# A change to a kernel

A Trainium2 kernel in raw Bass. Each change is traced through the code before it is run; then its result is given, and at the end why.

## The inputs

From the reference program:

~~~python
kernel_name = 'mk_macaron_d1_jaxref_r4_7565a8'
_drawn_inputs = setup_inputs
def setup_inputs(seed: int=0):
    np.random.seed(seed)
    _w = jnp.asarray
    def _L0_attn_setup():
        import jax, jax.numpy as jnp
        import numpy as np
        B, T, C, H = (2, 512, 256, 16)
        key = jax.random.key(seed)
        ks = jax.random.split(key, 6)
        x = jax.random.normal(ks[0], (B, T, C), dtype=jnp.float32)
        wq = jax.random.normal(ks[1], (C, H * 3), dtype=jnp.float32) * C ** (-0.5)
        wk = jax.random.normal(ks[2], (C, H * 3), dtype=jnp.float32) * C ** (-0.5)
        wv = jax.random.normal(ks[3], (C, C), dtype=jnp.float32) * C ** (-0.5)
        wo = jax.random.normal(ks[4], (C, C), dtype=jnp.float32) * C ** (-0.5)
        dirs = jax.random.normal(ks[5], (H, 3), dtype=jnp.float32)
        head_dirs = dirs / jnp.linalg.norm(dirs, axis=1, keepdims=True)
        scale = jnp.full((1,), 1.0 / np.sqrt(3.0), dtype=jnp.float32)
        return {'x': x, 'wq': wq, 'wk': wk, 'wv': wv, 'wo': wo, 'head_dirs': head_dirs, 'scale': scale}
    _L0_attn_in = _L0_attn_setup()
    def _L0_ffn_setup():
        import jax, jax.numpy as jnp
        import numpy as np
        DIM = 256
        HIDDEN = 768
        SCALE = 1.0 / 127.0
        def _dequant(w_int, dtype):
            return w_int.astype(dtype) * jnp.asarray(SCALE, dtype)
        key = jax.random.key(seed)
        k_x, k_g, k_u, k_d = jax.random.split(key, 4)
        x = jax.random.normal(k_x, (4, 512, DIM), dtype=jnp.float32)
        w_gate = jax.random.randint(k_g, (HIDDEN, DIM), -127, 128, dtype=jnp.int32)
        w_up = jax.random.randint(k_u, (HIDDEN, DIM), -127, 128, dtype=jnp.int32)
        w_down = jax.random.randint(k_d, (DIM, HIDDEN), -127, 128, dtype=jnp.int32)
        return {'x': x, 'w_gate': w_gate, 'w_up': w_up, 'w_down': w_down}
    _L0_ffn_in = _L0_ffn_setup()
    _d = {'L0_attn_x': _L0_attn_in['x'], 'L0_attn_wq': _L0_attn_in['wq'], 'L0_attn_wk': _L0_attn_in['wk'], 'L0_attn_wv': _L0_attn_in['wv'], 'L0_attn_wo': _L0_attn_in['wo'], 'L0_attn_head_dirs': _L0_attn_in['head_dirs'], 'L0_attn_scale': _L0_attn_in['scale'], 'L0_ffn_w_gate': _L0_ffn_in['w_gate'], 'L0_ffn_w_up': _L0_ffn_in['w_up'], 'L0_ffn_w_down': _L0_ffn_in['w_down']}
    _x0 = _d['L0_attn_x']
    _d['L0_attn_x'] = jax.random.normal(jax.random.fold_in(jax.random.key(seed), 1), (8, 1024, 256), dtype=_x0.dtype)
    del _x0
    return _d
def setup_inputs(seed=0):
    import zlib
    import numpy as np
    out = dict(_drawn_inputs(seed))
    spreads = {}
    factors = {'L0_attn_wq': 8.0,
     'L0_attn_wk': 8.0,
     'L0_attn_wv': 8.0,
     'L0_attn_wo': 8.0,
     'L0_attn_head_dirs': 8.0}
    for name, (base, spread) in spreads.items():
        noise = np.random.default_rng([zlib.crc32(name.encode()), seed]).standard_normal(out[name].shape)
        drawn = base * np.exp(spread * noise) if base else spread * noise
        out[name] = jnp.asarray(drawn.astype(out[name].dtype))
    for name, factor in factors.items():
        out[name] = (out[name] * factor).astype(out[name].dtype)
    return out
~~~

## The kernel

This version passes the check below. Parts that the changes do not touch are left out, as marked.

~~~python
import math
from contextlib import ExitStack
import concourse.bass as bass
from concourse import mybir
F32 = mybir.dt.float32
F32R = mybir.dt.float32r
BF16 = mybir.dt.bfloat16
I32 = mybir.dt.int32
ALU = mybir.AluOpType
ACT = mybir.ActivationFunctionType
AX_X = mybir.AxisListType.X
P = 128
CHUNK = 512
TPC = CHUNK // P
EPS = 1e-5
W_SCALE = 1.0 / 127.0
EXACT_MAX = 2048.0
MASKED = -1.0e30
SBUF_BASE = 16512
KEPT = 6528
LATE_INVERSE, LATE_PRODUCTS, LATE_OUTPUTS, LATE_ADDS = (0, 4), ((0, 2), (1, 0)), ((0, 4), (1, 1)), ((0, 5), (1, 2))
class Buffers:
    pass
class Layout:
    def __init__(self, nc, offset):
        self.nc, self.offset = nc, offset
    def skip(self, size):
        self.offset += size
        return self.offset - size
    def sb(self, name, shape, dt):
        size = math.prod(shape[1:]) * (2 if dt == BF16 else 4)
        at = self.skip((size + 31) // 32 * 32)
        return self.nc.alloc_sbuf_tensor_at(name, shape, dt, offset=at)
def ffn_buffers(nc, ctx, g, tag, lay, x_hi, x_lo, xn, w_lo, h_hi, h_lo):
    f = Buffers()
    f.tag = tag
# ... lines 37 to 43 left out
    def sem(name):
        return ctx.enter_context(nc.semaphore(f"{tag}_{name}"))
    f.int_loaded = [sem(f"int_loaded{n}") for n in range(3)]
# ... lines 47 to 50 left out
    f.xn_done, f.xt_done, f.xhi_done, f.xlo_done = (sem(n) for n in ("xn_done", "xt_done", "xhi_done", "xlo_done"))
# ... lines 52 to 56 left out
def ffn_stage(nc, ctx, g, f, w_gate, w_up, w_down, x_in, x_out, hooks):
    C = w_gate.shape[0]
    HID = w_gate.shape[1]
    KC = C // P
    MH = HID // P
    T = g.x.shape[1]
    NCH = T // TPC
    OUT_SCALE = 0.5 * W_SCALE * W_SCALE
# ... lines 65 to 67 left out
    NW = KC * HID
    w_hi, w_lo, w_f32 = g.w_hi, f.w_lo, g.w_f32
    w_ints = (w_f32 if first_ffn else f.w_loaded)[:, :].bitcast(I32)
    gate_up, xt_ps, y_ps = g.gate_up, g.xt_ps, g.y_ps
    x_hi, x_lo, xn, h_hi, h_lo, act_sb, h_sb = f.x_hi, f.x_lo, f.xn, f.h_hi, f.h_lo, f.act_sb, f.h_sb
    stats, mv, var_eps, rstd = f.stats, f.mv, f.var_eps, f.rstd
    int_loaded, hi_done, f32_done, lo_done = f.int_loaded, f.hi_done, f.f32_done, f.lo_done
    x_loaded, stats_done, mv_done, vareps_done, rstd_done = (
        f.x_loaded, f.stats_done, f.mv_done, f.vareps_done, f.rstd_done)
    xn_done, xt_done, xhi_done, xlo_done = f.xn_done, f.xt_done, f.xhi_done, f.xlo_done
    gate_done, up_done, act_done, h_done = f.gate_done, f.up_done, f.act_done, f.h_done
    hhi_done, hlo_done, y_done, x_done, x_stored = f.hhi_done, f.hlo_done, f.y_done, f.x_done, f.x_stored
    max_done, above_done, sum_done = f.max_done, f.above_done, f.sum_done
    parts = [slice(n * NW, (n + 1) * NW) for n in range(3)]
    def view(w, n):
        k = KC if n < 2 else MH
        return w[:, n * NW:(n + 1) * NW].rearrange("p (k n) -> p k n", k=k)
    def tiles(c):
        return x[:, c * TPC:(c + 1) * TPC, :]
    def half(c, n):
        return x[:, c * TPC + 2 * n:c * TPC + 2 * n + 2, :]
    def tile(c, i):
        return x[:, c * TPC + i, :]
    def wait(eng, semaphore, value):
        if value > 0:
            eng.wait_ge(semaphore, value)
    block = ctx.enter_context(nc.Block())
    @block.sync
    def _(sp):
        def load_weight(n):
            w = (w_gate, w_up, w_down)[n]
            sp.dma_start(w_ints[:, parts[n]].rearrange("p (k n) -> p k n", k=w.shape[0] // P),
                         w.rearrange("(k p) n -> p k n", p=P)).then_inc(int_loaded[n], 16)
        if first_ffn:
            for c in range(NCH):
                wait(sp, x_loaded[c % 2], c // 2 * 16)
                sp.dma_start(tiles(c), x_in[:, c * TPC:(c + 1) * TPC, :]).then_inc(x_loaded[c % 2], 16)
                if c == 0:
                    for n in range(3):
                        load_weight(n)
        else:
            for n in range(3):
                load_weight(n)
        hooks.sync(sp)
        if x_out is not None:
            for c in range(NCH):
                sp.wait_ge(x_done, (c + 1) * 2)
                sp.dma_start(x_out[:, c * TPC:(c + 1) * TPC, :], tiles(c)).then_inc(x_stored[c % 2], 16)
            for p in range(2):
                sp.wait_ge(x_stored[p], NCH // 2 * 16)
    @block.gpsimd
    def _(pool):
        hook = hooks.gpsimd(pool)
        def rstd_of(c):
            pool.wait_ge(mv_done, c + 1 - made)
            nc.gpsimd.tensor_tensor(var_eps[:, :], mv[:, :, 1], g.eps[:, 0:TPC], ALU.add).then_inc(vareps_done, 1)
            pool.wait_ge(vareps_done, c + 1 - made)
            nc.gpsimd.tensor_tensor(rstd[:, :], var_eps[:, :], g.neg_half[:, 0:TPC],
                                    ALU.pow).then_inc(rstd_done, 1)
        def step(c):
            if c + 1 < NCH:
                rstd_of(c + 1)
            for m in range(MH):
                n = c * MH + m
                pool.wait_ge(h_done, n + 1)
                pool.wait_ge(hhi_done, n + 1)
                wait(pool, y_done, (c - 1) * 2)
                nc.gpsimd.tensor_tensor(h_lo[c % 2][:, m, :], h_sb[:, m % 3, :], h_hi[c % 2][:, m, :],
                                        ALU.subtract).then_inc(hlo_done, 1)
                hook(c, m)
        if first_ffn:
            pool.wait_ge(g.consts_done, g.N_CONSTS)
            rstd_of(0)
        pool.wait_ge(g.flag_done, 1)
        has_low = pool.value_load(g.flag[0:1, 0:1], min_val=0, max_val=1 << 30)
        with pool.If(has_low > 0):
            for n in range(3):
                if first_ffn:
                    pool.wait_ge(hi_done, n + 1)
                    source = w_f32
                else:
                    pool.wait_ge(int_loaded[n], 16)
                    nc.gpsimd.tensor_copy(f.w_loaded[:, parts[n]], w_ints[:, parts[n]]).then_inc(f32_done, 1)
                    pool.wait_ge(f32_done, n + 1)
                    source = f.w_loaded
                nc.gpsimd.tensor_tensor(w_lo[:, parts[n]], source[:, parts[n]], w_hi[:, parts[n]],
                                        ALU.subtract).then_inc(lo_done, 1)
        for c in range(NCH):
            step(c)
        hook(NCH, 0)
    @block.scalar
    def _(act):
        hook = hooks.scalar(act)
        def split_x(c):
            for kc in range(KC):
                act.wait_ge(xt_done, (c - made) * KC + kc + 1)
                nc.scalar.copy(x_hi[c % 2][:, kc, :], xt_ps[:, kc, :]).then_inc(xhi_done, 1)
        def step(c):
            def h_high(m):
                n = c * MH + m
                act.wait_ge(h_done, n + 1)
                wait(act, y_done, (c - 1) * 2)
                nc.scalar.copy(h_hi[c % 2][:, m, :], h_sb[:, m % 3, :]).then_inc(hhi_done, 1)
            for m in range(MH):
                n = c * MH + m
                act.wait_ge(gate_done, n + 1)
                wait(act, h_done, n - 2)
                nc.scalar.activation(act_sb[:, m % 3, :], gate_up[:, m % 2, 0, :], ACT.Silu,
                                     scale=W_SCALE).then_inc(act_done, 1)
                if m >= 1:
                    h_high(m - 1)
                if m == 4 and c + 1 < NCH:
                    split_x(c + 1)
                hook(c, m)
            h_high(MH - 1)
        def f32_weight(n):
            act.wait_ge(int_loaded[n], 16)
            nc.scalar.copy(w_f32[:, parts[n]], w_ints[:, parts[n]]).then_inc(f32_done, 1)
        def high_weight(n):
            act.wait_ge(f32_done, n + 1)
            nc.scalar.copy(w_hi[:, parts[n]], w_f32[:, parts[n]]).then_inc(hi_done, 1)
        if first_ffn:
            f32_weight(0)
            high_weight(0)
            f32_weight(1)
            f32_weight(2)
            split_x(0)
            high_weight(1)
            high_weight(2)
        hook(-1, 0)
        for c in range(NCH):
            step(c)
    @block.vector
    def _(dve):
        hook = hooks.vector(dve)
        def ln_stats(c):
            if first_ffn:
                dve.wait_ge(x_loaded[c % 2], c // 2 * 16 + 16)
            for i in range(TPC):
                last = nc.vector.bn_stats(stats[:, i, :], tile(c, i))
            last.then_inc(stats_done, 1)
        def ln_gather():
            for i in range(TPC):
                last = nc.vector.bn_aggr(mv[:, i, :], stats[:, i, :])
            last.then_inc(mv_done, 1)
        def ln_norm(c):
            dve.wait_ge(rstd_done, c + 1 - made)
            wait(dve, xt_done, (c - made) * KC)
            for i in range(TPC):
                last = nc.vector.tensor_scalar(xn[:, i, :], tile(c, i), mv[:, i, 0:1], rstd[:, i:i + 1],
                                               ALU.subtract, ALU.mult)
            last.then_inc(xn_done, 1)
        def split_x(c):
            for kc in range(KC):
                dve.wait_ge(xhi_done, (c - made) * KC + kc + 1)
                nc.vector.tensor_tensor(x_lo[c % 2][:, kc, :], xt_ps[:, kc, :], x_hi[c % 2][:, kc, :],
                                        ALU.subtract).then_inc(xlo_done, 1)
        def residual(c, n):
            dve.wait_ge(y_done, c * 2 + n + 1)
            nc.vector.scalar_tensor_tensor(out=half(c, n), in0=y_ps[:, n, :, :], scalar=OUT_SCALE,
                                           in1=half(c, n), op0=ALU.mult, op1=ALU.add).then_inc(x_done, 1)
        def step(c):
            def up(m):
                n = c * MH + m
                dve.wait_ge(act_done, n + 1)
                dve.wait_ge(up_done, n + 1)
                wait(dve, hlo_done, n - 2)
                nc.vector.tensor_tensor(h_sb[:, m % 3, :], act_sb[:, m % 3, :], gate_up[:, m % 2, 1, :],
                                        ALU.mult).then_inc(h_done, 1)
            for m in range(MH):
                if m == 0 and c + 1 < NCH:
                    ln_stats(c + 1)
# ... lines 240 to 251 left out
        def largest_integer(n):
            dve.wait_ge(f32_done, n + 1)
            nc.vector.tensor_reduce(g.int_max[:, n:n + 1], w_f32[:, parts[n]], AX_X, ALU.max,
                                    apply_absolute_value=True).then_inc(max_done, 1)
# ... lines 256 to 272 left out
    def _(pe):
        hook = hooks.tensor(pe)
        def transpose_x(c):
            pe.wait_ge(xn_done, c + 1 - made)
            wait(pe, xlo_done, c * KC)
            hooks.free_xt(pe, c)
            for kc in range(KC):
                for i in range(TPC):
                    last = nc.tensor.transpose(xt_ps[:, kc, i * P:(i + 1) * P],
                                               xn[:, i, kc * P:(kc + 1) * P], g.ident[:, :])
                last.then_inc(xt_done, 1)
        def products(n, m, moving_hi, moving_lo, exact):
            for kc in range(KC):
                s = slice(m * P, (m + 1) * P)
                yield view(w_hi, n)[:, kc, s], moving_hi[:, kc, :]
                yield view(w_hi, n)[:, kc, s], moving_lo[:, kc, :]
                if not exact:
                    yield view(w_lo, n)[:, kc, s], moving_hi[:, kc, :]
                    yield view(w_lo, n)[:, kc, s], moving_lo[:, kc, :]
        def stage(exact):
            def down(c, i):
                if i == 0:
                    pe.wait_ge(hlo_done, (c + 1) * MH)
                    hooks.free_y(pe, c)
                if i % 2 == 0:
# ... lines 298 to 311 left out
            def step(c):
                pe.wait_ge(xlo_done, (c + 1) * KC)
                if c == 0 and not exact:
                    pe.wait_ge(lo_done, 3)
# ... lines 316 to 350 left out
HPG = 4
ROWS = 32
HD3 = 3
PARTS = 3
PROBS = 4
BANKS = 7
ROW_MAX = HD3 * PARTS * PARTS
ROW_ALL = ROW_MAX + PARTS
SIDE = {"MT": (230, "act", 477), "XT": (440, "act", 477), "QK": (860, "dve", 400), "V": (860, "act", 260),
        "WO": (860, "dve", 340)}
def columns(pieces):
    return sum(n for _, _, n, _ in pieces)
SEQ_PARTS = 4
class Clocks:
    SWITCH, READ, FREE = 97.0, 300.0, 110.0
    QUEUE = {"SAVE": (1900.0, 2000.0), "LK": (450.0, 2700.0), "LQ": (400.0, 2200.0), "NM": (2850.0, 1400.0),
             "OW": (500.0, 2200.0), "OR": (660.0, 2200.0), "SR": (500.0, 3000.0), "IW": (500.0, 1200.0),
             "IR": (700.0, 4000.0)}
    SMALL = (0.0, 598.25, 74.53, 368.65, -286.80)
    HUNGRY, WAITED, SINGLE, LAG, IN_MODE, TURN = 1.91, 1.84, 206.64, 3703.07, -261.99, 164.23
    def __init__(self):
        self.free = {"pe": 0.0, "act": 0.0, "dve": 0.0, "pool": 0.0, "sp": 0.0}
        self.bank = [0.0] * BANKS
        self.done = {}
        self.later = []
        self.mode = None
    def move(self, kind, ready):
        busy, landing = self.QUEUE[kind]
        self.free["sp"] = max(self.free["sp"], ready) + busy
        return self.free["sp"] + landing
    def read(self, engine, start, busy):
        self.free[engine] = max(self.free[engine], start) + busy
        return self.free[engine]
    def switch(self, mode):
        return self.SWITCH if self.mode not in (None, mode) else 0.0
    def multiply(self, mode, busy, after=0.0):
        start = max(self.free["pe"], after) + self.switch(mode)
        self.mode = mode
        self.free["pe"] = start + busy
        return self.free["pe"]
    def banks_at(self, k):
        return sorted(self.bank)[k - 1] + self.FREE if k else 0.0
    def take_bank(self):
        n = min(range(BANKS), key=lambda k: self.bank[k])
        self.bank[n] = 1e18
        return n
def attention_plan(NT, NG):
# ... lines 398 to 409 left out
    early = len([1 for u in exp_units if u[0] == 0])
    first_half = len([1 for u in max_units if u[0] == 0])
    NE, NM = len(exp_units), len(max_units)
    def group(n):
        return n // NG, n % NG
    def side_work(s):
        return {0: [("STAT", 1, 0), ("AGGR", 1, 0), ("NORM", 1, 0)] + [("WO", -1, n) for n in range(per)] +
                   [("XT", 1, 0, 0), ("XT", 1, 0, 1), ("QK", 1, 0), ("QK", 1, 1), ("STAT", 1, 1), ("AGGR", 1, 1)],
                1: [("V", 1, n) for n in range(per)] +
                   [("NORM", 1, 1), ("XT", 1, 1, 0), ("XT", 1, 1, 1), ("QK", 1, 2), ("QK", 1, 3)],
                2: [("WO", -1, n) for n in range(per, NT)] + [("V", 1, n) for n in range(per, NT)]}.get(s, [])
    def at_unit(s, u):
        return {(0, 4): [("VA", 0, NG - 1)], (3, 4): [("VA", 1, 0)], (3, 5): [("VA", 1, 1)],
                (3, 6): [("VA", 1, 2)]}.get((s, u), [])
    c = Clocks()
    done = c.done
    def seen(*key):
        return done.get(key, 0.0)
    def unit_of(e):
        return exp_units[e[3]] if e[0] == "S" else max_units[e[3]]
    def burst_times(members):
        masks, tiles = 0.0, [0.0] * HPG
        for e in members:
            _, pieces, masked = unit_of(e)
            masks += 55 * len(masked)
            tiles[e[4]] += sum(max(0.417 * n, 91.0) for _, _, n, _ in pieces) + 10
        return max(tiles), masks
# ... lines 437 to 455 left out
    def after(t, *e):
        c.later.append((t, e))
# ... lines 458 to 500 left out
    def stage(s):
# ... lines 502 to 519 left out
        def exps(e):
            return max(seen("S", e[2], e[3], j) for j in range(HPG)) + c.FREE
        def side_ready(e):
            before = {"XT": ("NORM", *e[2:3]), "WO": ("ON", e[2] // per, NG // 2 - 1),
                      "QK": ("XT", e[2] // 2, 1), "V": ("XT", e[2] // per, 1)}[e[0]]
            return seen(*before) + c.FREE
        def usable_scores(now):
            if not scores:
                return []
            u = scores[0][0]
            if values and u >= (values[0][3] + PROBS if values[0][2] == s else PROBS - 1):
                return []
            if u in (0, early) and seen("NM", s, int(u > 0)) > now + 50:
                return []
            return [x for x in scores[:HPG] if x[0] == u]
# ... lines 535 to 557 left out
        while scores or maxima or values or work or turns:
# ... lines 559 to 646 left out
            else:
# ... lines 648 to 651 left out
                spent += busy if choice == "side" else 0.0
                d = c.bank[n] = c.read(engine, t + c.READ + (300 if e[0] == "QK" else 0), reader)
                done[(e[0], *e[2:])] = d
                if e[0] == "QK":
                    done["P", e[2]] = c.read("pool", d + 150, 1200)
                    if e[2] == SEQ_PARTS - 1:
# ... lines 658 to 661 left out
                    out.append((("NM", *e[1:]), ()))
        return out
    done["MM", 0, 1], done["NM", 0, 1] = 1.0, 1e17
    for s in range(3 * NG):
        stage(s % NG)
    body = [e for s in range(NG) for e in stage(s)]
    turn = iter(range(1 << 30))
    def lines(events):
        return [(e, tuple(next(turn) % BANKS for _ in users(e))) for e in events]
    def users(e):
        return e[2] if e[0] == "B" else (e,) if e[0] in SIDE else ()
    def bursts(half):
        return [("B", 1, tuple(("max", 1, 0, u, j, u * HPG + j) for j in range(HPG)))
                for u in (range(first_half) if half == 0 else range(first_half, NM))]
    early_work = {(2, 0): [("FOLD", 1)],
                  (14, 1): [("STAT", 1, 0), ("AGGR", 1, 0)], (14, 4): [("NORM", 1, 0)],
                  (14, 5): [("STAT", 1, 1), ("AGGR", 1, 1)],
                  (15, 0): [("XT", 1, 0, 0), ("XT", 1, 0, 1)],
                  (15, 1): [("NORM", 1, 1), ("QK", 1, 0), ("QK", 1, 1), ("V", 1, 0), ("V", 1, 1)],
                  (15, 2): [("V", 1, 2), ("V", 1, 3), ("XT", 1, 1, 0), ("XT", 1, 1, 1)],
                  (15, 3): [("QK", 1, 2), ("QK", 1, 3)]}
    values = [("V", 1, n) for n in range(per, NT)]
    first, others = bursts(0), bursts(1)
    prologue = [("CLEAR", 1), ("LK", 1, 0), ("LQ", 1, 0, 0), ("LQ", 1, 0, 1), ("LQ", 1, 1, 0)]
    prologue += [("LK", 1, g) for g in range(1, NG - 1)]
    prologue += first[:2] + values[:2] + first[2:] + values[2:] + [("MM", 1, 0, 0), ("MT", 1, 0, 0), ("NM", 1, 0, 0)]
    prologue += [("VA", 1, g) for g in range(NG - 1)] + others + [("MM", 1, 0, 1)]
    epilogue = [(e[0], 0, *e[2:]) for e, _ in body if e[0] != "B" and e[1] < 0]
    last_value = [e for e in epilogue if e[0] == "PV"]
    ending = [(e, (), ()) for e in epilogue if e[0] not in ("PV", "WO")]
    def part(keep):
        out = []
        for e, banks in body:
            if e[0] == "B":
                kept = [(m, n) for m, n in zip(e[2], banks) if keep(m)]
                if kept:
                    out.append((("B", 0, tuple(m for m, _ in kept)), tuple(n for _, n in kept)))
            elif keep(e):
                out.append((e, banks))
        return out
    def final(e):
        return e[1] <= 0 or (e[0] in ("STAT", "AGGR", "NORM", "XT") and e[2] == 0)
    sections = [lines(prologue), part(lambda e: e[1] >= 0), body, part(final) + lines(last_value)]
    beginning, spare = [], {4: None, 5: None}
# ... lines 706 to 729 left out
def Attention(nc, ctx, g_, ffn1, ffn2, between, kept, large, wq, wk, wv, wo, head_dirs, scale, B):
    x = g_.x
    C = wv.shape[0]
    KC = C // P
    H = head_dirs.shape[0]
    HD = C // H
    NG = H // HPG
    T = x.shape[1]
    NT = T // B
    SEQ = NT * P
    NTC = SEQ // CHUNK
    QKW = H * HD3
    K0 = 64
    QT = 2 * P
    exp_units, early, max_units, first_half, sections, beginning, ending = attention_plan(NT, NG)
    NE, NC, NM = len(exp_units), len(exp_units) * HPG, len(max_units) * HPG
    NMH, first_max = len(max_units), first_half * HPG
    def sem(name):
        return ctx.enter_context(nc.semaphore(f"at_{name}"))
    def keep(name, shape, dt):
        return kept.sb(f"at_{name}", shape, dt)
    w_qk = keep("w_qk", [P, KC, P], F32)
# ... lines 752 to 793 left out
    with ExitStack() as psum:
        banks = psum.enter_context(nc.psum_tensor("at_banks", [P, BANKS, CHUNK], F32))
        o_ps = psum.enter_context(nc.psum_tensor("at_o_ps", [P, CHUNK], F32))
    q_dram = nc.dram_tensor("q_rows_dram", [B, H, ROWS, SEQ], BF16).ap()
    k_dram = nc.dram_tensor("k_rows_dram", [B, H, ROWS, SEQ], BF16).ap()
# ... lines 799 to 802 left out
    o_dram = nc.dram_tensor("o_rows_dram", [B, NTC, NG, HPG, ROWS, CHUNK], F32).ap()
    inv_dram = nc.dram_tensor("inv_sum_dram", [B, NTC, H, CHUNK], F32).ap()
    stats_done, mv_done, vareps_done, rstd_done, xn_done = (
        sem(n) for n in ("stats_done", "mv_done", "vareps_done", "rstd_done", "xn_done"))
    xt_ready, xt_copied = sem("xt_ready"), sem("xt_copied")
    qk_ready, qk_first, qk_rest_done, qk_second, qk_third = (
        sem(n) for n in ("qk_ready", "qk_first", "qk_rest_done", "qk_second", "qk_third"))
    v_ready, v_copied, v_placed = sem("v_ready"), sem("v_copied"), sem("v_placed")
# ... lines 811 to 826 left out
    wo_ready, x_done = sem("wo_ready"), sem("x_done")
    SAVES = PARTS * PARTS * 16
    LOADS = HPG * 16
    NQ, NX = SEQ // QT, 2 * KC
    GE, GC, GM = NG * NE, NG * NC, NG * NM
    def freed(e):
        kind, db = e[0], e[1]
        if kind == "S":
            return exp_done, GC, (db * NG + e[2]) * NC + e[5] + 1
        if kind == "max":
            return max_done, GM, (db * NG + e[2]) * NM + e[5] + 1
        if kind == "MT":
            return max_t_done, NG * NTC, (db * NG + e[2]) * NTC + e[3] + 1
        if kind == "XT":
            return xt_copied, NX, db * NX + e[2] * KC + e[3] + 1
        s, n = {"QK": (qk_rest_done, NQ), "V": (v_copied, NT), "WO": (x_done, NT)}[kind]
        return s, n, db * n + e[2] + 1
    KINDS = {"sync": ("SAVE", "LK", "LQ", "NM", "OW", "OR", "SR", "IW", "IR"),
# ... lines 845 to 848 left out
    def emit_all(events, kinds, emit, b, at):
        for e, used, held in events:
            if e[0] == "B":
                mine = [(m, u, h) for m, u, h in zip(e[2], used, held) if m[0] in kinds]
                if "B" in kinds:
                    emit(e, used, held, b, at)
                for m, u, h in mine:
                    emit(m, (u,), (h,), b, at)
            elif e[0] in kinds:
                emit(e, used, held, b, at)
    def run(kinds, emit):
        emit_all(sections[0], kinds, emit, -1, lambda per, c: c - per)
        emit_all(sections[1], kinds, emit, 0, lambda per, c: c)
        for b in range(1, B - 1):
            emit_all(sections[2], kinds, emit, b, lambda per, c, b=b: b * per + c)
        emit_all(sections[3], kinds, emit, B - 1, lambda per, c: (B - 1) * per + c)
    def begin(where, kinds, emit):
        emit_all([x for at_chunk, x in beginning if at_chunk == where], kinds, emit, -1, lambda per, c: c - per)
    def end(kinds, emit):
        emit_all(ending, kinds, emit, B - 1, lambda per, c: (B - 1) * per + c)
    pool_waits, dve_waits, sp_waits = sem("pool_waits"), sem("dve_waits"), sem("sp_waits")
    def wait(eng, semaphore, value, passed=None):
        if not (isinstance(value, int) and value <= 0):
            w = eng.wait_ge(semaphore, value)
            if passed is not None:
                w.then_inc(passed, 1)
    def xn_of(b):
        return ffn1.xn if b < 0 else xn
    def repeated(mask, n):
        return mask[:, :].rearrange("p (o n) -> p o n", o=1).broadcast_to([P, n, P])
    def calls(db, g, u, j=0):
        return (db * NG + g) * NC + u * HPG + j
    def sync_emit(sp):
        def emit(e, used, held, b, at):
            kind, db = e[0], e[1]
            if kind == "SAVE":
                wait(sp, qk_first, at(NQ, (db + 1) * NQ), sp_waits)
                wait(sp, qk_third, at(NQ, (db + 1) * NQ), sp_waits)
                of_k, n = divmod(e[2], PARTS)
                for m in range(PARTS):
# ... lines 889 to 898 left out
            elif kind == "LQ":
                _, _, g, c = e
                s = slice(c * CHUNK, (c + 1) * CHUNK)
                wait(sp, q_saved, at(SAVES, (db + 1) * SAVES), sp_waits)
                wait(sp, pv_done, at(GE, (db * NG + g - 2) * NE + (early if c == 0 else NE)), sp_waits)
                rows = q_dram[bass.ds(b + db, 1), g * HPG:(g + 1) * HPG, :, s].rearrange("o h r t -> (o h r) t")
                sp.dma_start(q_rows[:, g % 2, s], rows).then_inc(q_loaded[g % 2][c], 16)
# ... lines 906 to 921 left out
            elif kind in ("OR", "IR"):
                _, _, c, k = e
                s = slice(c * CHUNK, (c + 1) * CHUNK)
                if kind == "OR":
                    wait(sp, o_written[c][k], at(KC * 16, (db + 1) * KC * 16), sp_waits)
                    wait(sp, wo_ready, at(NT, (db - 1) * NT + (c + 1) * TPC), sp_waits)
                    rows = o_dram[b + db, c, k * KC:(k + 1) * KC, :, 0:HD, :].rearrange("g j d t -> (g j) d t")
                    sp.dma_start(o_c[:, k, s], rows).then_inc(oc_loaded[c][k], 16)
# ... lines 930 to 942 left out
    def gpsimd_emit(pool):
        def emit(e, used, held, b, at):
# ... lines 945 to 958 left out
            elif kind == "QK":
                n = db * NQ + e[2]
                s = slice(e[2] * QT, (e[2] + 1) * QT)
                wait(pool, qk_rest_done, at(NQ, n + 1), pool_waits)
                wait(pool, q_saved, at(SAVES, db * SAVES))
                wait(pool, k_saved, at(SAVES, db * SAVES), pool_waits)
                nc.gpsimd.tensor_copy(qk_parts[:, 1, s], qk_rest[:, e[2] % 2, :]).then_inc(qk_second, 1)
                wait(pool, qk_second, at(NQ, n + 1))
                nc.gpsimd.tensor_tensor(qk_parts[:, 2, s], qk_rest[:, e[2] % 2, :], qk_parts[:, 1, s],
                                        ALU.subtract).then_inc(qk_third, 1)
            elif kind == "MM":
# ... lines 970 to 980 left out
                wait(pool, mt_ready, at(NG * NTC, n), pool_waits)
                nc.gpsimd.tensor_copy(parts[0], m).then_inc(max_first, 1)
                wait(pool, max_first, at(NG * NTC, n + 1))
                nc.gpsimd.tensor_tensor(rest, m, parts[0], ALU.subtract).then_inc(max_rest_done, 1)
                wait(pool, max_rest_done, at(NG * NTC, n + 1), pool_waits)
                nc.gpsimd.tensor_copy(parts[1], rest).then_inc(max_second, 1)
                wait(pool, max_second, at(NG * NTC, n + 1))
                nc.gpsimd.tensor_tensor(parts[2], rest, parts[1], ALU.subtract).then_inc(max_parts_done, 1)
            elif kind == "ON":
                _, _, c, k = e
# ... lines 991 to 994 left out
            elif kind == "VA":
                g = e[2]
                wait(pool, v_copied, at(NT, (db + 1) * NT))
                wait(pool, pv_done, at(GE, ((db - 1) * NG + g + 1) * NE), pool_waits)
                hs = slice(g * HPG, (g + 1) * HPG)
# ... lines 1000 to 1004 left out
    def scalar_emit(act):
        def emit(e, used, held, b, at):
# ... lines 1007 to 1015 left out
            elif kind == "O":
                _, _, g, tc = e
                wait(act, pv_done, at(GE, (db * NG + g) * NE + (early if tc == 0 else NE)))
                wait(act, o_written[tc][g // KC], at(KC * 16, db * KC * 16))
                nc.scalar.copy(o_t[:, g, tc * CHUNK:(tc + 1) * CHUNK], o_ps[:, :]).then_inc(o_done, 1)
            elif kind == "XT":
                _, _, h, kc = e
                wait(act, xt_ready, at(NX, db * NX + h * KC + kc + 1))
                wait(act, v_ready, at(NT, db * NT + h * TPC))
                wait(act, qk_ready, at(NQ, db * NQ + h * NQ // 2))
                if b < 0:
                    act.wait_ge(rows_set, 2 * 16)
                if b + db == B:
                    act.wait_ge(q_saved, B * SAVES)
                    act.wait_ge(k_saved, B * SAVES)
                    nc.scalar.copy(ffn2.x_hi[0][:, kc, :], banks[:, used[0], :]).then_inc(xt_copied, 1)
                else:
                    nc.scalar.copy(xn_t[:, kc, :], banks[:, used[0], :]).then_inc(xt_copied, 1)
            elif kind == "QK":
                t = e[2]
                wait(act, qk_ready, at(NQ, db * NQ + t + 1))
                wait(act, q_saved, at(SAVES, db * SAVES))
                wait(act, k_saved, at(SAVES, db * SAVES))
# ... lines 1039 to 1045 left out
            else:
                i = e[2]
                wait(act, v_ready, at(NT, db * NT + i + 1))
                wait(act, v_placed, at(NG, db * NG))
                nc.scalar.copy(v_sb[:, i, :], banks[:, used[0], 0:C]).then_inc(v_copied, 1)
        return emit
    def vector_emit(dve):
        def token_tile(b, db, i):
            return x[:, bass.ds((b + db) % B * NT + i, 1), :].rearrange("p a c -> p (a c)")
        def emit(e, used, held, b, at):
            kind, db = e[0], e[1]
            if kind == "FOLD":
# ... lines 1058 to 1072 left out
                nc.vector.tensor_copy(ident_bf[:], g_.ident[:]).then_inc(fold, 1)
            elif kind == "STAT":
                h = e[2]
                for i in range(TPC):
                    last = nc.vector.bn_stats(stats[:, i, :], token_tile(b, db, h * TPC + i))
                last.then_inc(stats_done, 1)
            elif kind == "AGGR":
                n = db * 2 + e[2]
                wait(dve, xn_done, at(2, n))
                wait(dve, stats_done, at(2, n + 1), dve_waits)
                for i in range(TPC):
                    last = nc.vector.bn_aggr(mv[:, i, :], stats[:, i, :])
                last.then_inc(mv_done, 1)
            elif kind == "NORM":
                h = e[2]
                n = db * 2 + h
                wait(dve, rstd_done, at(2, n + 1))
                wait(dve, xt_ready, at(NX, n * KC))
                if b < 0:
                    dve.wait_ge(ffn1.xt_done, x.shape[1] // TPC * KC)
                for i in range(TPC):
                    last = nc.vector.tensor_scalar(xn_of(b)[:, i, :], token_tile(b, db, h * TPC + i), mv[:, i, 0:1],
                                                   rstd[:, i:i + 1], ALU.subtract, ALU.mult)
                last.then_inc(xn_done, 1)
            elif kind == "XT":
                if b + db == B:
                    kc = e[3]
                    wait(dve, xt_copied, at(NX, db * NX + kc + 1))
                    nc.vector.tensor_tensor(ffn2.x_lo[0][:, kc, :], banks[:, used[0], :], ffn2.x_hi[0][:, kc, :],
                                            ALU.subtract).then_inc(ffn2.xlo_done, 1)
            elif kind == "QK":
                n = db * NQ + e[2]
                wait(dve, qk_first, at(NQ, n + 1))
                wait(dve, qk_third, at(NQ, db * NQ + e[2] - 1))
                s = slice(e[2] * QT, (e[2] + 1) * QT)
                nc.vector.tensor_tensor(qk_rest[:, e[2] % 2, :], banks[:, used[0], 0:QT], qk_parts[:, 0, s],
                                        ALU.subtract).then_inc(qk_rest_done, 1)
            elif kind == "max":
                _, _, g, m, j, turn = e
# ... lines 1112 to 1132 left out
            else:
                i = e[2]
                wait(dve, wo_ready, at(NT, db * NT + i + 1))
                nc.vector.tensor_tensor(token_tile(b, db, i), banks[:, used[0], 0:C], token_tile(b, db, i),
                                        ALU.add).then_inc(x_done, 1)
        return emit
    def tensor_emit(pe):
# ... lines 1140 to 1153 left out
        def emit(e, used, held, b, at):
            kind, db = e[0], e[1]
            free = {}
            for h in held:
                if h is not None and h[0] == "XT" and b + h[1] == B:
                    pe.wait_ge(ffn2.xlo_done, h[3] + 1)
                elif h is not None:
                    semaphore, per, count = freed(h)
# ... lines 1162 to 1194 left out
            elif kind == "PV":
                _, _, g, u = e
                tc, pieces, _ = exp_units[u]
                if u == 0:
                    wait(pe, v_placed, at(NG, db * NG + g + 1))
                if u in (0, early):
                    wait(pe, o_done, at(NG * 2, (db * NG + g) * 2 + tc))
                wait(pe, exp_done, at(GC, calls(db, g, u + 1)))
                for k, off, n, o in pieces:
                    for j in range(HPG):
                        last = nc.tensor.matmul(o_ps[ROWS * j:ROWS * (j + 1), off:off + n],
                                                v_aug[:, k, g * HPG + j, :],
                                                probs[:, (g * NE + u) % PROBS, j, o:o + n],
                                                start=(u in (0, early)), stop=(u in (early - 1, NE - 1)))
                last.then_inc(pv_done, 1)
            elif kind == "MT":
                _, _, g, c = e
                wait(pe, max_parts_done, at(NG * NTC, (db * NG + g) * NTC + c + 1))
                for i in range(TPC):
                    last = nc.tensor.matmul(banks[:, used[0], i * P:(i + 1) * P], max_parts[:, i, :],
                                            ident_bf[:, :], start=True, stop=True)
                last.then_inc(mt_ready, 1)
            elif kind == "XT":
                _, _, h, kc = e
                wait(pe, xn_done, at(2, db * 2 + h + 1))
                if b < 0 and h == 0:
                    pe.wait_ge(ffn1.xlo_done, x.shape[1] // TPC * KC)
                for i in range(TPC):
                    last = nc.tensor.transpose(banks[:, used[0], i * P:(i + 1) * P],
                                               xn_of(b)[:, i, kc * P:(kc + 1) * P], g_.ident[:, :])
                last.then_inc(xt_ready, 1)
            elif kind == "QK":
                h, t = e[2] // 2, e[2] % 2 * QT
                wait(pe, xt_copied, at(NX, db * NX + (h + 1) * KC))
                for kc in range(KC):
                    last = nc.tensor.matmul(banks[:, used[0], 0:QT], w_qk[:, kc, :], xn_t[:, kc, t:t + QT],
                                            start=(kc == 0), stop=(kc == KC - 1))
                last.then_inc(qk_ready, 1)
            elif kind == "V":
                h, t = e[2] // TPC, e[2] % TPC * P
                wait(pe, xt_copied, at(NX, db * NX + (h + 1) * KC))
                for kc in range(KC):
# ... lines 1237 to 1239 left out
            else:
# ... lines 1241 to 1244 left out
                for kc in range(KC):
                    last = nc.tensor.matmul(banks[:, used[0], 0:C], o_c[:, kc, i * P:(i + 1) * P], w_o[:, kc, :],
                                            start=(kc == 0), stop=(kc == KC - 1))
                last.then_inc(wo_ready, 1)
        return emit
    self = Buffers()
    self.early, self.late = Buffers(), Buffers()
# ... lines 1252 to 1268 left out
    def early_gpsimd(pool):
        emit = gpsimd_emit(pool)
        def hook(c, m):
            if (c, m) == (1, 0):
                pool.wait_ge(ffn1.hi_done, 3)
                pool.wait_ge(g_.flag_done, 1)
                nc.gpsimd.memset(minus_one[:], -1.0).then_inc(ones_set, 1)
# ... lines 1276 to 1279 left out
                                        base=0, pattern=[[-1, P]], channel_multiplier=1).then_inc(masks_done, 1)
                nc.gpsimd.affine_select(out=past[:], in_=past[:], compare_op=ALU.is_ge, fill=MASKED,
                                        base=0, pattern=[[1, P]], channel_multiplier=-1).then_inc(masks_done, 1)
            begin((c, m), KINDS["gpsimd"], emit)
        return hook
    def early_scalar(act):
        emit = scalar_emit(act)
        return lambda c, m: begin((c, m), KINDS["scalar"], emit)
    def early_vector(dve):
        emit = vector_emit(dve)
        nc.vector.memset(w_qk[:], 0.0).then_inc(qk_cleared, 1)
        return lambda c, m: begin((c, m), KINDS["vector"], emit)
    def early_tensor(pe):
        emit = tensor_emit(pe)
        return lambda c, m: begin((c, m), KINDS["tensor"], emit)
    def nothing(pe, c):
        pass
    self.early.sync, self.early.gpsimd, self.early.scalar = early_sync, early_gpsimd, early_scalar
    self.early.vector, self.early.tensor = early_vector, early_tensor
    self.early.free_xt, self.early.free_y = nothing, nothing
    def main(stage):
        block = stage.enter_context(nc.Block())
        @block.sync
        def _(sp):
            sp.dma_start(w_o[:, :, :], wo.rearrange("(k p) n -> p k n", p=P)).then_inc(o_loaded, 16)
            run(KINDS["sync"], sync_emit(sp))
        @block.gpsimd
        def _(pool):
            run(KINDS["gpsimd"], gpsimd_emit(pool))
        @block.scalar
        def _(act):
            run(KINDS["scalar"], scalar_emit(act))
        @block.vector
        def _(dve):
            run(KINDS["vector"] + ("WO",), vector_emit(dve))
        @block.tensor
        def _(pe):
            run(KINDS["tensor"] + ("WO",), tensor_emit(pe))
    self.main = main
    def late_sync(sp):
        end(KINDS["sync"], sync_emit(sp))
    def late_gpsimd(pool):
        emit = gpsimd_emit(pool)
        def hook(c, m):
            if (c, m) in LATE_PRODUCTS:
                k = LATE_PRODUCTS.index((c, m))
                for e, used, held in [x for x in ending if x[0][0] == "ON" and x[0][2] == k]:
                    emit(e, used, held, B - 1, lambda per, n: (B - 1) * per + n)
        return hook
    def late_scalar(act):
        emit = scalar_emit(act)
        def hook(c, m):
            if c < 0:
                end(("O",), emit)
            if (c, m) == (1, 0):
                for k in range(KC):
                    act.wait_ge(o_written[NTC - 1][k], B * KC * 16)
        return hook
    def out_of(i):
        ps = g_.y_ps if i < TPC else g_.xt_ps[:, :, :].rearrange("p a (b n) -> p a b n", n=C)
        return ps[:, i % TPC // 2, i % 2, :]
    def late_vector(dve):
        emit = vector_emit(dve)
        def hook(c, m):
            if (c, m) == LATE_INVERSE:
                end(("RC",), emit)
            if (c, m) in LATE_ADDS:
                k = LATE_ADDS.index((c, m))
                for i in range(k * TPC, (k + 1) * TPC):
                    dve.wait_ge(wo_ready, (B - 1) * NT + i + 1)
                    row = x[:, (B - 1) * NT + i, :]
                    nc.vector.tensor_tensor(row, out_of(i), row, ALU.add).then_inc(x_done, 1)
        return hook
    def late_tensor(pe):
        def hook(c, m):
            if (c, m) in LATE_OUTPUTS:
                k = LATE_OUTPUTS.index((c, m))
                pe.wait_ge(on_done, ((B - 1) * NTC + k + 1) * KC)
                if k == 0:
                    pe.wait_ge(o_done, B * NG * 2)
                else:
                    pe.wait_ge(ffn2.xlo_done, 2 * KC)
                for i in range(k * TPC, (k + 1) * TPC):
                    for kc in range(KC):
                        last = nc.tensor.matmul(out_of(i), o_c[:, kc, i * P:(i + 1) * P], w_o[:, kc, :],
                                                start=(kc == 0), stop=(kc == KC - 1))
                    last.then_inc(wo_ready, 1)
        return hook
    def late_free_xt(pe, c):
        if c == 2:
            pe.wait_ge(x_done, B * NT)
    def late_free_y(pe, c):
        if c == 0:
            pe.wait_ge(x_done, (B - 1) * NT + TPC)
    self.late.sync, self.late.gpsimd, self.late.scalar = late_sync, late_gpsimd, late_scalar
    self.late.vector, self.late.tensor = late_vector, late_tensor
    self.late.free_xt, self.late.free_y = late_free_xt, late_free_y
    return self
def macaron(nc, x_in, wq, wk, wv, wo, head_dirs, scale, w_gate, w_up, w_down, out):
    B, SEQ, C = x_in.shape
    T = B * SEQ // P
    KC, MH = C // P, w_gate.shape[1] // P
    W = 3 * KC * MH * P
    x_tiles = x_in.rearrange("b (i p) c -> p (b i) c", p=P)
    out_tiles = out.rearrange("b (i p) c -> p (b i) c", p=P)
    with ExitStack() as ctx:
        lay = Layout(nc, SBUF_BASE)
        g = Buffers()
        g.x = lay.sb("x", [P, T, C], F32)
        g.ident = lay.sb("ident", [P, P], F32)
        g.ones = lay.sb("ones", [P, 1], F32)
        g.neg_half = lay.sb("neg_half", [P, 8], F32)
# ... lines 1392 to 1396 left out
        g.flag_done = ctx.enter_context(nc.semaphore("flag_done"))
        g.consts_done = ctx.enter_context(nc.semaphore("consts_done"))
        g.N_CONSTS = 5
        with ExitStack() as psum:
            g.gate_up = psum.enter_context(nc.psum_tensor("gate_up", [P, 2, 2, CHUNK], F32))
            g.xt_ps = psum.enter_context(nc.psum_tensor("xt_ps", [P, KC, CHUNK], F32))
            g.y_ps = psum.enter_context(nc.psum_tensor("y_ps", [P, TPC // 2, 2, C], F32))
# ... lines 1404 to 1413 left out
        ffn1 = ffn_buffers(nc, ctx, g, "ffn1", one, x_hi, x_lo, xn, w_lo, h_hi, h_lo)
        early = Layout(nc, between.offset)
# ... lines 1416 to 1424 left out
        ffn2 = ffn_buffers(nc, ctx, g, "ffn2", two, [x_0[0], x_1[0]], [x_0[1], x_1[1]], xn, w_lo,
                           [h_0[0], h_1[0]], [h_0[1], h_1[1]])
        ffn2.w_loaded = w_loaded
# ... lines 1428 to 1431 left out
            def _(pool):
                nc.gpsimd.memset(g.ones[:], 1.0).then_inc(g.consts_done, 1)
                nc.gpsimd.memset(g.neg_half[:], -0.5).then_inc(g.consts_done, 1)
                nc.gpsimd.memset(g.ident[:], 0.0).then_inc(g.consts_done, 1)
                nc.gpsimd.memset(g.eps[:], EPS).then_inc(g.consts_done, 1)
                pool.wait_ge(g.consts_done, 4)
                nc.gpsimd.affine_select(out=g.ident[:], in_=g.ident[:], compare_op=ALU.not_equal, fill=1.0,
                                        base=0, pattern=[[-1, P]], channel_multiplier=1).then_inc(g.consts_done, 1)
# ... lines 1440 to 1445 left out
def kernel(L0_attn_x, L0_attn_wq, L0_attn_wk, L0_attn_wv, L0_attn_wo, L0_attn_head_dirs, L0_attn_scale,
# ... lines 1447 to 1458 left out
    aps = [nc.dram_tensor(name, a.shape, mybir.dt.from_np(a.dtype), kind="ExternalInput").ap()
           for name, a in arrays.items()]
    out = nc.dram_tensor("out", arrays["x_in"].shape, F32, kind="ExternalOutput").ap()
# ... lines 1462 to 1465 left out
~~~

## The check

Each version is built for the chip and then run in the instruction-level simulator with its race detector on. The run must end, and the outputs must be finite and agree with the reference within bounds. A version can fail by a data race, a semaphore race, a deadlock, NaN or inf, wrong values, a read of memory that it has not written, or a refusal by the build. The simulator fills memory that was never written with NaN and refuses most reads of bytes that still belong to an earlier tile. The race detector takes semaphore waits and drains, with what follows from them, as order. Queue order serves between TensorE's matmuls and transposes, except in the row-tile case below; on another engine it does not order a compute instruction's write after an earlier compute instruction's read, whatever the distance. It also counts as data races, when nothing orders them, two engines on one PSUM bank and 32-partition quadrant, reads included; two matmuls from different row tiles of one tiling mode into one bank and quadrant; and two Pool instructions in which different Q7 cores both read or both write the same 16 partitions, the cores being counted from each operand's start partition. A wait on an engine's compute instruction covers its earlier compute instructions. Most reads of SBUF or PSUM bytes last written under another tensor's name are refused, padding included.

## Change 1, to the kernel above

~~~diff
--- before.py
+++ after.py
@@ -17,8 +17,8 @@
 EXACT_MAX = 2048.0
 MASKED = -1.0e30
 SBUF_BASE = 16512
-KEPT = 6528
-LATE_INVERSE, LATE_PRODUCTS, LATE_OUTPUTS, LATE_ADDS = (0, 4), ((0, 2), (1, 0)), ((0, 4), (1, 1)), ((0, 5), (1, 2))
+KEPT = 4352
+LATE_INVERSE, LATE_PRODUCTS, LATE_OUTPUTS, LATE_ADDS = (0, 3), ((0, 1), (0, 5)), ((0, 5), (1, 5)), ((0, 5), (1, 5))
 class Buffers:
     pass
 class Layout:
@@ -91,13 +91,15 @@
     def wait(eng, semaphore, value):
         if value > 0:
             eng.wait_ge(semaphore, value)
+    def ints(n):
+        return w_ints[:, parts[n]].rearrange("p (k n) -> p k n", k=KC if n < 2 else MH)
+    def weights(n):
+        return (w_gate, w_up, w_down)[n].rearrange("(k p) n -> p k n", p=P)
     block = ctx.enter_context(nc.Block())
     @block.sync
     def _(sp):
         def load_weight(n):
-            w = (w_gate, w_up, w_down)[n]
-            sp.dma_start(w_ints[:, parts[n]].rearrange("p (k n) -> p k n", k=w.shape[0] // P),
-                         w.rearrange("(k p) n -> p k n", p=P)).then_inc(int_loaded[n], 16)
+            sp.dma_start(ints(n), weights(n)).then_inc(int_loaded[n], 16)
         if first_ffn:
             for c in range(NCH):
                 wait(sp, x_loaded[c % 2], c // 2 * 16)
@@ -105,9 +107,6 @@
                 if c == 0:
                     for n in range(3):
                         load_weight(n)
-        else:
-            for n in range(3):
-                load_weight(n)
         hooks.sync(sp)
         if x_out is not None:
             for c in range(NCH):
@@ -146,6 +145,7 @@
                     pool.wait_ge(hi_done, n + 1)
                     source = w_f32
                 else:
+                    pool.dma_start(ints(n), weights(n)).then_inc(int_loaded[n], 16)
                     pool.wait_ge(int_loaded[n], 16)
                     nc.gpsimd.tensor_copy(f.w_loaded[:, parts[n]], w_ints[:, parts[n]]).then_inc(f32_done, 1)
                     pool.wait_ge(f32_done, n + 1)
@@ -213,6 +213,7 @@
         def ln_norm(c):
             dve.wait_ge(rstd_done, c + 1 - made)
             wait(dve, xt_done, (c - made) * KC)
+            hooks.free_xn(dve, c)
             for i in range(TPC):
                 last = nc.vector.tensor_scalar(xn[:, i, :], tile(c, i), mv[:, i, 0:1], rstd[:, i:i + 1],
                                                ALU.subtract, ALU.mult)
@@ -674,12 +675,13 @@
         return [("B", 1, tuple(("max", 1, 0, u, j, u * HPG + j) for j in range(HPG)))
                 for u in (range(first_half) if half == 0 else range(first_half, NM))]
     early_work = {(2, 0): [("FOLD", 1)],
-                  (14, 1): [("STAT", 1, 0), ("AGGR", 1, 0)], (14, 4): [("NORM", 1, 0)],
-                  (14, 5): [("STAT", 1, 1), ("AGGR", 1, 1)],
-                  (15, 0): [("XT", 1, 0, 0), ("XT", 1, 0, 1)],
-                  (15, 1): [("NORM", 1, 1), ("QK", 1, 0), ("QK", 1, 1), ("V", 1, 0), ("V", 1, 1)],
-                  (15, 2): [("V", 1, 2), ("V", 1, 3), ("XT", 1, 1, 0), ("XT", 1, 1, 1)],
-                  (15, 3): [("QK", 1, 2), ("QK", 1, 3)]}
+                  (13, 1): [("STAT", 1, 0), ("AGGR", 1, 0)], (13, 5): [("NORM", 1, 0)],
+                  (14, 0): [("XT", 1, 0, 0), ("XT", 1, 0, 1)],
+                  (14, 1): [("QK", 1, 0), ("QK", 1, 1), ("V", 1, 0), ("V", 1, 1)],
+                  (14, 2): [("V", 1, 2), ("V", 1, 3)],
+                  (14, 3): [("STAT", 1, 1), ("AGGR", 1, 1)], (14, 5): [("NORM", 1, 1)],
+                  (15, 0): [("XT", 1, 1, 0), ("XT", 1, 1, 1)],
+                  (15, 1): [("QK", 1, 2), ("QK", 1, 3)]}
     values = [("V", 1, n) for n in range(per, NT)]
     first, others = bursts(0), bursts(1)
     prologue = [("CLEAR", 1), ("LK", 1, 0), ("LQ", 1, 0, 0), ("LQ", 1, 0, 1), ("LQ", 1, 1, 0)]
@@ -1089,7 +1091,7 @@
                 wait(dve, rstd_done, at(2, n + 1))
                 wait(dve, xt_ready, at(NX, n * KC))
                 if b < 0:
-                    dve.wait_ge(ffn1.xt_done, x.shape[1] // TPC * KC)
+                    dve.wait_ge(ffn1.xt_done, (x.shape[1] // TPC - 1 + h) * KC)
                 for i in range(TPC):
                     last = nc.vector.tensor_scalar(xn_of(b)[:, i, :], token_tile(b, db, h * TPC + i), mv[:, i, 0:1],
                                                    rstd[:, i:i + 1], ALU.subtract, ALU.mult)
@@ -1217,8 +1219,8 @@
             elif kind == "XT":
                 _, _, h, kc = e
                 wait(pe, xn_done, at(2, db * 2 + h + 1))
-                if b < 0 and h == 0:
-                    pe.wait_ge(ffn1.xlo_done, x.shape[1] // TPC * KC)
+                if b < 0:
+                    pe.wait_ge(ffn1.xlo_done, (x.shape[1] // TPC - 1 + h) * KC)
                 for i in range(TPC):
                     last = nc.tensor.transpose(banks[:, used[0], i * P:(i + 1) * P],
                                                xn_of(b)[:, i, kc * P:(kc + 1) * P], g_.ident[:, :])
@@ -1292,11 +1294,18 @@
     def early_tensor(pe):
         emit = tensor_emit(pe)
         return lambda c, m: begin((c, m), KINDS["tensor"], emit)
-    def nothing(pe, c):
+    def nothing(eng, c):
         pass
+    def early_free_xt(pe, c):
+        if c == x.shape[1] // TPC - 1:
+            pe.wait_ge(v_copied, TPC)
+            pe.wait_ge(qk_rest_done, NQ // 2)
+    def early_free_xn(dve, c):
+        if c == x.shape[1] // TPC - 1:
+            dve.wait_ge(xt_ready, KC)
     self.early.sync, self.early.gpsimd, self.early.scalar = early_sync, early_gpsimd, early_scalar
     self.early.vector, self.early.tensor = early_vector, early_tensor
-    self.early.free_xt, self.early.free_y = nothing, nothing
+    self.early.free_xt, self.early.free_xn, self.early.free_y = early_free_xt, early_free_xn, nothing
     def main(stage):
         block = stage.enter_context(nc.Block())
         @block.sync
@@ -1346,7 +1355,7 @@
             if (c, m) in LATE_ADDS:
                 k = LATE_ADDS.index((c, m))
                 for i in range(k * TPC, (k + 1) * TPC):
-                    dve.wait_ge(wo_ready, (B - 1) * NT + i + 1)
+                    dve.wait_ge(wo_ready, (B - 1) * NT + i // 2 * 2 + 2)
                     row = x[:, (B - 1) * NT + i, :]
                     nc.vector.tensor_tensor(row, out_of(i), row, ALU.add).then_inc(x_done, 1)
         return hook
@@ -1358,7 +1367,7 @@
                 if k == 0:
                     pe.wait_ge(o_done, B * NG * 2)
                 else:
-                    pe.wait_ge(ffn2.xlo_done, 2 * KC)
+                    pe.wait_ge(ffn2.xlo_done, 3 * KC)
                 for i in range(k * TPC, (k + 1) * TPC):
                     for kc in range(KC):
                         last = nc.tensor.matmul(out_of(i), o_c[:, kc, i * P:(i + 1) * P], w_o[:, kc, :],
@@ -1366,14 +1375,14 @@
                     last.then_inc(wo_ready, 1)
         return hook
     def late_free_xt(pe, c):
-        if c == 2:
+        if c == 3:
             pe.wait_ge(x_done, B * NT)
     def late_free_y(pe, c):
         if c == 0:
             pe.wait_ge(x_done, (B - 1) * NT + TPC)
     self.late.sync, self.late.gpsimd, self.late.scalar = late_sync, late_gpsimd, late_scalar
     self.late.vector, self.late.tensor = late_vector, late_tensor
-    self.late.free_xt, self.late.free_y = late_free_xt, late_free_y
+    self.late.free_xt, self.late.free_xn, self.late.free_y = late_free_xt, nothing, late_free_y
     return self
 def macaron(nc, x_in, wq, wk, wv, wo, head_dirs, scale, w_gate, w_up, w_down, out):
     B, SEQ, C = x_in.shape
~~~

### Trace

1. Hunks in diff order.
- `KEPT` 6528 to 4352 (SBUF layout); the `LATE_*` hook positions move.
- `ints`, `weights` helpers; ffn2's weight loads leave SP and go into Pool's `If(has_low > 0)`; `int_loaded[n]`.
- `ln_norm` gains `hooks.free_xn`.
- `early_work`: half 0 starts at chunk 13, half 1 at (14,3); `ffn1.xn`, banks, `xn_t`.
- NORM waits `ffn1.xt_done` at (15+h)·2; XT waits `ffn1.xlo_done` at (15+h)·2.
- `early_free_xt`, `early_free_xn` for c = 15.
- Late adds wait per pair; `xlo_done` 3·KC; `late_free_xt` at c == 3.

2. Numbers. T = 64, NCH = 16, MH = 6, KC = 2, NT = 8, NQ = 4, NX = 4, B = 8. PSUM: `gate_up` 4 banks, `xt_ps` 2, `y_ps` 2. The attention tensors `banks` (7) and `o_ps` (1) are allocated in a separate stack, so they cover the same eight banks. Under that aliasing `xt_ps` is banks 4 and 5, which agrees with `spare = {4: None, 5: None}`; `y_ps[:, 1]` lies on `o_ps`.

3. `KEPT`. The lines that use it, and most `keep` calls (752 to 793, 1404 to 1424), are left out. The diff adds no kept buffer and removes none. Whether 4352 bytes hold the kept set cannot be summed from the printed lines; this stays an open risk.

4. Pool weight load. `pool.dma_start(ints(n), weights(n))` is int32 to int32, DRAM to SBUF, legal from GpSimd. It is followed at once by `pool.wait_ge(int_loaded[n], 16)`. In ffn2 the other printed reader, `f32_weight`, sits under `if first_ffn`. The integers lie in −127..127, below `EXACT_MAX` = 2048, so the branch is likely not taken. The removed SP block held no waits, only three increments whose printed waiter is in that branch.

5. Early half 0 against ffn1's use of `xn`. The DVE order at lines 240 to 251 is left out. Transposes of chunk c+1 must finish before ACT's `split_x(c + 1)` at m == 4 of step c. NORM(1,0) at (13,5) writes `ffn1.xn` after `ffn1.xt_done >= 30`, meaning chunks 0..14 are transposed; that is reachable by (13,4). XT(1,0,·) at PE (14,0) waits `xlo_done >= 30`, so banks 4 and 5 have been read for chunk 14. `ln_norm(15)` waits `xt_ready >= 2`, which covers both XT readers of `xn`.

6. `transpose_x(15)` into banks 4, 5. It waits `v_copied >= 4` and `qk_rest_done >= 2`. V(1,3)'s copy sits in ACT hook (14,2), before `split_x(15)` at m == 4; QK's DVE work is at (14,1). The ACT wait covers ACT's earlier XT and QK copies. A cycle arises only if PE issues `transpose_x(15)` before its hook (14,2), and that position is left out (316 to 350). The passing schedule put PE matmuls at (0,4) behind `xlo_done >= 4`-type ordering only at (1,1), which gives no bound on it.

7. Early half 1. STAT(1,1) at (14,3) reads tokens of chunk 1, long finished. AGGR waits the attention `xn_done >= 1`. NORM(1,1) at (14,5) waits `xt_ready >= 2` and `ffn1.xt_done >= 32`, the last transposes. XT(1,1) at (15,0) waits `xlo_done >= 32`; ACT's copy into `xn_t` waits `v_ready >= 4` and `qk_ready >= 2`. These readers of `xn_t` are all covered.

8. Late k = 0 on `y_ps`. PE hook (0,5) waits `on_done >= (14+1)·2 = 30`. Pool emits ON for c = 0 at (0,1), behind `h_done >= 2`, which DVE reaches without PE's hook. PE also waits `o_done >= 64`, freeing `o_ps`. `out_of(0)`, `out_of(1)` share bank `y_ps[:,0]`; 2 and 3 share `y_ps[:,1]`. DVE at (0,5) waits 58, 58, 60, 60. Each read starts only after both tiles of its bank are written, so PE writes a different bank meanwhile. `late_free_y(0)` holds `down(0)` until `x_done >= 60`.

9. Is there a cycle at (0,5)? DVE's `up(5)` needs `act_done >= 6` and `up_done >= 6`. If PE's hook follows the gate and up matmuls of m = 5, both arrive. `hlo_done >= 3` needs Pool past (0,2), thus past ON at (0,1), whose waits (991 to 994) are left out. RC for the ending moved to DVE (0,3). ON of c = 0 precedes it in both versions, so it cannot depend on that RC. ON of c = 1 at Pool (0,5) follows RC at (0,3), then IW and IR on SP; DVE's (0,3) needs only `hlo_done >= 1`, from m = 0. No cycle shows.

10. Late k = 1 on `xt_ps`. PE (1,5) waits `ffn2.xlo_done >= 6`: chunk 0 gives 2 (from attention XT), chunk 1 gives 4, chunk 2 gives 6. `split_x(2)` on ACT runs at (1,4); DVE's follows `xhi_done`, and must precede DVE's hook (1,5), which waits `wo_ready` 62 and 64. DVE placement is left out; step 7's NORM at (14,5) and the old XT at (15,0) fit `split_x` falling within the step. If DVE's `split_x` came after hook (1,5), PE and DVE would deadlock. `transpose_x(3)` waits `x_done >= 64`, after the adds at (1,5). `transpose_x(2)` now precedes the late matmuls and waits `xlo_done >= 4`.

11. Residual rows. The late adds write `x` rows 56..63, chunks 14 and 15. `ln_stats(14)` comes twelve steps later on DVE, with waits on Pool and PE that follow `x_done >= 64` through `late_free_xt(3)`. The adds at (0,5) come before `residual(0, ·)`, which touches chunk 0 only.

12. Aliasing in ffn2. `o_c` and `w_o` are now read until (1,5), `o_c` written by ON until Pool (0,5). ffn2 writes `h_hi[1]`, `h_lo[1]` from (1,0), `x_hi[1]` at (0,4), `x_hi[0]` again at (1,4). Does any of these overlay `o_c`? ACT's hook at (1,0) waits only `o_written`, which points to `o_t` under the chunk-1 buffers, not `o_c`. The old version read `o_c` at (1,1), after `h_hi[1][:, 0]` could be written. The layout (1416 to 1424) is left out, so the later slices m = 1..5 are not provably clear. Likewise the early work now starts at chunk 13, and most of the lines that place its buffers are left out.

13. Weighing. Every printed wait matches its count. The riskiest new access is `transpose_x(15)` overwriting banks 4 and 5 after early V and QK use, closed by `pe.wait_ge(v_copied, TPC)` and `pe.wait_ge(qk_rest_done, NQ // 2)`. Open risks rest on unseen lines: the smaller `KEPT`, DVE's `split_x` position, and layout overlap. The forecast is a pass.

Verdict before the run: it passes the check (chance of passing: 62 in 100).

### Result

The version passed the check. It also gave the right result on a Trainium2 chip.

## Why change 1 passed

A near version failed with a data race:

~~~text
PsumBankConflict: PSUM bank conflict (core 0): DVE READ(y_ps) and the earlier PE WRITE(y_ps) both use PSUM bank 6, partitions 0-31, and nothing orders them: the earlier instruction is PE instruction #8565 and engine DVE is only synchronized with PE instructions through #8563.
Prior Instruction I-28755 :  PE Matmult out=[dt.float32@y_ps_set+256:[[1024, 128], [1, 256]]] in=[dt.float32@at_w_o_119_set+256:[[512, 128], [1, 256]], dt.float32@at_o_c_118_set+1152:[[2048, 128], [1, 128]]] start_tensor_calc=False stop_tensor_calc=True tile_size=(128, 128) tile_position=(0, 0)  update:S[at_wo_ready]++1
[cut]
~~~

From that version to this one:

~~~diff
--- before.py
+++ after.py
@@ -1356,5 +1356,5 @@
                 k = LATE_ADDS.index((c, m))
                 for i in range(k * TPC, (k + 1) * TPC):
-                    dve.wait_ge(wo_ready, (B - 1) * NT + i + 1)
+                    dve.wait_ge(wo_ready, (B - 1) * NT + i // 2 * 2 + 2)
                     row = x[:, (B - 1) * NT + i, :]
                     nc.vector.tensor_tensor(row, out_of(i), row, ALU.add).then_inc(x_done, 1)
~~~

The late adds of the last batch were the easiest place to break. `out_of(i)` returns `ps[:, i % TPC // 2, i % 2, :]`, and two tiles of 256 fp32 fill one 2 KiB bank, so tiles 0 and 1 share a bank, as do 2 and 3. The Trainium skill, "PSUM — Partial Sum Buffer", states that two engines on one bank and quadrant collide even on disjoint columns; the check counts this as a race.

With `wo_ready >= 56 + i + 1`, the add of tile 0 starts at 57 while TensorE may still write tile 1. The near version's message shows a PE write to `y_ps` at offset 256 from `o_c` and `w_o`, which is tile 1, unordered with a DVE read of bank 6, likely the add of tile 0. The new `i // 2 * 2 + 2` gives 58, 58, 60, 60, then 62, 62, 64, 64, so both tiles of a bank are complete before either is read.

The old wait also stands in the passing kernel. There the outputs came at (0,4) and (1,1) and the adds one slot later, at (0,5) and (1,2). DVE's `up_done` wait on a later matmul likely covered them (hook positions not printed). The change puts outputs and adds in the same slot, removing that cover.

The trace in hindsight. Step 8 decided it: it found the shared banks and the waits 58, 58, 60, 60; step 10 gave 62 and 64. Step 13 named `transpose_x(15)` as the riskiest access, whereas the near run failed at the late add.

Step 1 lists the hunks of the diff correctly. One inference in step 9 does not hold: the lower slot number of ON does not show that it cannot depend on RC, because Pool and DVE run apart and `up(3)` and `up(4)` need only `hlo_done >= 1` and `>= 2`, which Pool has given before its hook at (0,1). Step 12 is one slot early for `h_hi[1]`: ACT issues `h_high(m - 1)` at `m >= 1`, so its first write comes at (1,1), not (1,0). Steps 3, 5, 6, 9, 10 and 12 rested on left-out lines: the kept set, hook and `split_x` positions, the ON waits, the ffn2 layout. The pass settles `KEPT` = 4352, the suspected cycles at (14,2), (0,5) and (1,5), and the `o_c` overlap for these inputs. The load in `If(has_low > 0)` was likely not run.

To carry over. When a change moves a PSUM reader closer to its matmuls, check that its wait covers every matmul into the same bank, not only the tile it reads. An order that came from a later wait in the old schedule may be gone.
